# A change to a kernel

A Trainium2 kernel in raw Bass. Each change is traced through the code before it is run; then its result is given, and at the end why.

## The inputs

The reference program's inputs, by name, type and shape:

~~~text
x: float32 [16, 128, 512]
ctx_2048: float32 [16, 128, 512]
L0_xattn_Wq: float32 [512, 128]
L0_xattn_Wkv: float32 [1024, 128]
L0_xattn_Wout: float32 [128, 512]
L0_xattn_bout: float32 [128]
L0_ffn_w_gate: float32 [2048, 512]
L0_ffn_w_up: float32 [2048, 512]
L0_ffn_w_down: float32 [512, 2048]
L1_xattn_Wq: float32 [128, 128]
L1_xattn_bq: float32 [128]
L1_xattn_Wk: float32 [128, 128]
L1_xattn_bk: float32 [128]
L1_xattn_Wv: float32 [128, 128]
L1_xattn_bv: float32 [128]
L1_xattn_Wo: float32 [128, 128]
L1_xattn_bo: float32 [128]
L1_ffn_gate_weight: float32 [32, 512]
L1_ffn_gate_up_proj: float32 [32, 384, 512]
L1_ffn_down_proj: float32 [32, 512, 192]
L1_ffn_similarity: float32 [32, 32]
~~~

## The kernel

This version passes the check below. Parts that the changes do not touch are left out, as marked.

~~~python
import concourse.bass as bass
from concourse import mybir
from contextlib import ExitStack
F32 = mybir.dt.float32
F16 = mybir.dt.float16
BF16 = mybir.dt.bfloat16
U32 = mybir.dt.uint32
I32 = mybir.dt.int32
ACT = mybir.ActivationFunctionType
ALU = mybir.AluOpType
AX = mybir.AxisListType
P = 128
B, S, D = 16, 128, 512
KD = D // P
H = 8
DH0 = 64
DH1 = 16
FF = 2048
NC_ = FF // P
E, TOPK, SEL = 32, 8, 4
# ... lines 21 to 26 stand in the diff
MAGIC = 12582912.0
WS = 64.0
HS = 2.0 ** -10
def block_products(nc, out, pairs, start, stop):
    for n, (a, b) in enumerate(pairs):
        last = nc.tensor.matmul(out, a, b, start=start and n == 0, stop=stop and n == len(pairs) - 1)
    return last
def layer_norm_scales(nc, tag, stats, mv, rstd):
    with ExitStack() as ctx:
        veps = ctx.enter_context(nc.sbuf_tensor(tag + "veps", [P, B], F32))
        root = ctx.enter_context(nc.sbuf_tensor(tag + "root", [P, B], F32))
        t = ctx.enter_context(nc.sbuf_tensor(tag + "newton", [P, B], F32))
        step = ctx.enter_context(nc.semaphore(tag + "ln_step"))
        rooted = ctx.enter_context(nc.semaphore(tag + "ln_rooted"))
        block = ctx.enter_context(nc.Block())
        @block.vector
        def _(dve):
            for b in range(B):
                dve.bn_aggr(mv[:, b, :], stats[:, b, :]).then_inc(step, 1)
            dve.wait_ge(step, B)
            dve.tensor_scalar(veps[:, :], mv[:, :, 1], LN_EPS, None, ALU.add).then_inc(step, 1)
            dve.wait_ge(rooted, 1)
            dve.reciprocal(rstd[:, :], root[:, :]).then_inc(step, 1)
            dve.wait_ge(step, B + 2)
            dve.tensor_tensor(t[:, :], rstd[:, :], rstd[:, :], ALU.mult).then_inc(step, 1)
# ... lines 52 to 54 left out
            dve.tensor_scalar(t[:, :], t[:, :], -0.5, 1.5, ALU.mult, ALU.add).then_inc(step, 1)
            dve.wait_ge(step, B + 5)
            dve.tensor_tensor(rstd[:, :], rstd[:, :], t[:, :], ALU.mult).then_inc(step, 1)
        @block.scalar
        def _(act):
            act.wait_ge(step, B + 1)
            act.activation(root[:, :], veps[:, :], ACT.Sqrt).then_inc(rooted, 1)
def split_weights(nc, tag, items):
    with ExitStack() as ctx:
        loaded = ctx.enter_context(nc.semaphore(tag + "w_loaded"))
        scaled = ctx.enter_context(nc.semaphore(tag + "w_scaled"))
        high = ctx.enter_context(nc.semaphore(tag + "w_high"))
        block = ctx.enter_context(nc.Block())
        @block.sync
        def _(sp):
            for src, raw, _, _ in items:
                sp.dma_start(raw, src).then_inc(loaded, 16)
            sp.wait_ge(loaded, 16 * len(items))
        @block.gpsimd
        def _(pool):
            pool.wait_ge(loaded, 16 * len(items))
            for _, raw, _, _ in items:
                pool.tensor_scalar(raw, raw, WS, None, ALU.mult).then_inc(scaled, 1)
        @block.scalar
        def _(act):
            for n, (_, raw, hi, _) in enumerate(items):
                act.wait_ge(scaled, n + 1)
                act.activation(hi, raw, ACT.Copy).then_inc(high, 1)
        @block.vector
        def _(dve):
            for n, (_, raw, hi, lo) in enumerate(items):
                dve.wait_ge(high, n + 1)
                dve.tensor_tensor(lo, raw, hi, ALU.subtract)
# ... lines 88 to 90 left out
        def _(pool):
            nc.clear_and_free_semaphores(semaphores)
def dynamic(t, i):
    if isinstance(i, int):
        return t[:, i, :]
    return t[:, bass.ds(i, 1), :].rearrange("p a n -> p (a n)")
def need(eng, sem, count):
    if not isinstance(count, int) or count > 0:
        eng.wait_ge(sem, count)
# ... lines 100 to 113 left out
def attention(nc, layer, x_all, stats, mv, rstd, d):
# ... lines 115 to 123 left out
    MR = 64 if L0 else 96
# ... lines 125 to 129 left out
    with ExitStack() as ctx:
        sb = lambda n, s, t: ctx.enter_context(nc.sbuf_tensor(f"a{layer}_{n}", s, t))
        sem = lambda n: semaphores.append(nc.alloc_semaphore(name=f"a{layer}_{n}")) or semaphores[-1]
        ps = lambda n, s: ctx.enter_context(nc.psum_tensor(f"a{layer}_{n}", s, F32))
        if L0:
# ... lines 135 to 138 left out
            with nc.sbuf_tensor("a0_wraw", [P, 3, H * DH0], F32) as raw:
# ... lines 140 to 145 left out
        else:
# ... lines 147 to 153 left out
            with nc.sbuf_tensor("a1_wraw", [P, 5, P], F32) as raw:
# ... lines 155 to 172 left out
        sums = sb("sums", [P, 2, D], F32)
# ... lines 174 to 186 left out
        block = ctx.enter_context(nc.Block())
# ... lines 188 to 254 left out
            def turn(batch):
                n2, n1 = after(batch, 0, 2 * H)[0], after(batch, 0, H)[0]
                if exists(n2):
                    need(sp, inputs_split, n2[0])
                    load_context(n2[0])
                if exists(n1):
                    stack(n1)
# ... lines 262 to 649 left out
        sb = lambda n, s, t: ctx.enter_context(nc.sbuf_tensor("qw_" + n, s, t))
        sem = lambda n: ctx.enter_context(nc.semaphore("qw_" + n))
        raw = sb("raw", [P, 3, N], F32)
        part = sb("part", [P, 3, P], F32)
# ... lines 654 to 657 left out
        loaded, step, one_set, summed = [sem(f"loaded{n}") for n in range(3)], sem("step"), sem("one_set"), sem("summed")
        block = ctx.enter_context(nc.Block())
        @block.sync
        def _(sp):
            for n, name in enumerate(("wgT", "wuT", "wdT")):
                sp.dma_start(raw[:, n, :].rearrange("p (k n) -> p k n", k=N // d[name].shape[1]),
                             d[name].rearrange("(k p) n -> p k n", p=P)).then_inc(loaded[n], 16)
            for n in range(3):
                sp.wait_ge(loaded[n], 16)
        @block.gpsimd
        def _(pool):
            pool.memset(ones[:, :], 1.0).then_inc(one_set, 1)
        @block.tensor
        def _(pe):
            pe.wait_ge(one_set, 1)
            for n in range(3):
                pe.wait_ge(step, 9 * n + 2)
                nc.tensor.matmul(total[:, n:n + 1], ones[:, :], psum_in[:, n:n + 1], start=True, stop=True).then_inc(summed, 1)
# ... lines 676 to 679 left out
                def link(ins):
                    at[0] += 1
                    ins.then_inc(step, 1)
                    dve.wait_ge(step, at[0])
# ... lines 684 to 695 left out
def ternary_ffn(nc, x_all, stats, mv, rstd, ident, d):
    G = 4
    NA, NB = 4, 4
    with ExitStack() as ctx:
        sb = lambda n, s, t: ctx.enter_context(nc.sbuf_tensor("f_" + n, s, t))
        sem = lambda n: ctx.enter_context(nc.semaphore("f_" + n))
# ... lines 702 to 729 left out
        ps_gu = ctx.enter_context(nc.psum_tensor("f_gu", [P, 4, G * P], F32))
        ps_f = ctx.enter_context(nc.psum_tensor("f_f", [P, 4, NA * P], F32))
        const_in, const_set, gmean_set = sem("const_in"), sem("const_set"), sem("gmean_set")
# ... lines 733 to 741 left out
        block = ctx.enter_context(nc.Block())
# ... lines 743 to 747 left out
        def _(sp):
            sp.dma_start(r[:, :], d["had"]).then_inc(const_in, 16)
            sp.dma_start(ident32[:, :], d["ident"]).then_inc(const_in, 16)
            sp.wait_ge(const_in, 32)
        @block.gpsimd
        def _(pool):
            pool.sem_inc(low_done, C2)
            pool.memset(ones[:, :], 1.0).then_inc(const_set, 1)
            pool.memset(magic[:, :], MAGIC).then_inc(const_set, 1)
            pool.wait_ge(const_in, 32)
            pool.tensor_copy(wide(had[:, :, :]), r[:, :]).then_inc(const_set, 1)
            with pool.Fori(0, B // G) as g:
                for a in range(NA):
                    pool.wait_ge(high_done, NA * g + a + 1)
                    pool.tensor_tensor(hl[:, NB * a:NB * a + NB, :], h[:, a % 2, :, :], hh[:, NB * a:NB * a + NB, :],
                                       ALU.subtract).then_inc(low_done, 1)
        @block.tensor
        def _(pe):
# ... lines 766 to 785 left out
            def turn(g, last_turn):
# ... lines 787 to 813 left out
                for t in range(G):
# ... lines 815 to 821 left out
                    for c in range(NC_):
                        last = nc.tensor.transpose(qT_ps[:, c, :], q[:, P * c:P * c + P], ident[:, :])
# ... lines 824 to 836 left out
        def _(act):
# ... lines 838 to 841 left out
            xT = ps_gu[:, 3, :].bitcast(BF16)[:, 0:KD * P].rearrange("p (k n) -> p k n", n=P)
# ... lines 843 to 870 left out
        def _(dve):
# ... lines 872 to 876 left out
            at = [0]
            done = [0]
            def link(ins):
                at[0] += 1
                ins.then_inc(step, 1)
                dve.wait_ge(step, done[0] + at[0])
# ... lines 883 to 903 left out
            def turn(g, last_turn):
# ... lines 905 to 939 left out
                for t in range(G):
# ... lines 941 to 943 left out
                    dve.tensor_scalar(q[:, :], r[:, :], -MAGIC, 127.0, ALU.add, ALU.min).then_inc(q2_ready, 1)
# ... lines 945 to 950 left out
                    dve.scalar_tensor_tensor(xb, ps_gu[:, 2, :], small[:, t % 2, 5:6], xb, ALU.mult, ALU.add).then_inc(y_added, 1)
                    dve.wait_ge(y_added, i + 1 + C)
                    dve.bn_stats(dynamic(stats, i), xb)
                if not last_turn:
                    assert at[0] == STEPS
# ... lines 956 to 959 left out
def mixture_of_experts(nc, x_all, mv, rstd, ident, d, out):
    T = B
    with ExitStack() as ctx:
        sb = lambda n, s, t: ctx.enter_context(nc.sbuf_tensor("m_" + n, s, t))
        xT = sb("xT", [P, 2 * KD, T * P], F16)
        comb = sb("comb", [P, T, E], F32)
# ... lines 966 to 977 stand in the diff
def lower_kept(eng, flags):
    return eng.value_load(flags[0:1, 1:2], min_val=0, max_val=1)
def ahead(e, k):
    n, q, half = e
    return (n + k, (q + k) % 2, half + (q + k) // 2)
def over_tiles(eng, turn):
    for n in range(3):
        turn((n, n % 2, n // 2))
    with eng.Fori(1, B // 2 - 1) as it:
        turn((2 * it + 1, 1, it))
        turn((2 * it + 2, 0, it + 1))
    turn((B - 1, 1, B // 2 - 1))
def scatter_tokens(pool, slot, tokens, table, idx_now, tok_now, set_, scattered, held, first):
    def turn(tile):
        n, q, half = tile
        need(pool, scattered[q], 16 * SEL * half)
        pool.sem_inc(held, 1)
        at = TOPK * n + first
        pool.tensor_copy(idx_now[:, q, :], slot[:, at:at + SEL] if isinstance(n, int) else slot[:, bass.ds(at, SEL)]).then_inc(set_, 1)
        pool.tensor_copy(tok_now[:, q:q + 1], tokens[:, n:n + 1] if isinstance(n, int) else tokens[:, bass.ds(n, 1)]).then_inc(set_, 1)
        need(pool, set_, 2 * n + 2)
        pool.sem_inc(held, 1)
        for k in range(SEL):
            pool.indirect_dma_start(table, bass.IndirectOffsetOnAxis(ap=idx_now[:, q, k:k + 1], axis=0), tok_now[:, q:q + 1], None,
                                    bounds_check=E * CAP - 1, oob_is_err=False).then_inc(scattered[q], 16)
# ... lines 1003 to 1009 stand in the diff
        sem = lambda n: ctx.enter_context(nc.semaphore("r_" + n))
        held = sem("waits_held")
        gw_h, gw_l = sb("gw_h", [P, KD * E], F16), sb("gw_l", [P, KD * E], F16)
        with nc.sbuf_tensor("r_gw_raw", [P, KD * E], F32) as raw:
            split_weights(nc, "r_", [(d["gate_w"], raw[:, :], gw_h[:, :], gw_l[:, :])])
        ident16 = sb("ident16", [P, P], F16)
        ident32 = sb("ident32", [P, P], F32)
        before = sb("before", [P, P], F32)
        before_b, ones_b = sb("before_b", [P, P], BF16), sb("ones_b", [P, P], BF16)
        iota = sb("iota", [P, E], F32)
        logits = sb("logits", [P, T, E], F32)
# ... lines 1021 to 1029 stand in the diff
        with nc.sbuf_tensor("r_xn", [P, 2, D], F32) as xn, nc.sbuf_tensor("r_xs", [P, 2, 2 * D], F16) as xs, \
                nc.psum_tensor("r_t", [P, 2, 2 * KD, P], F16) as ps_t, nc.psum_tensor("r_l", [P, 2, D], F32) as ps_l, nc.Block() as block:
            @block.sync
            def _(sp):
                sp.dma_start(ident32[:, :], d["ident"]).then_inc(const_in, 16)
                sp.dma_start(iota[:, :], d["iota"]).then_inc(const_in, 16)
                sp.dma_start(before[:, :], d["before"]).then_inc(const_in, 16)
# ... lines 1037 to 1059 stand in the diff
                    need(pool, high, n + 1)
                    pool.tensor_tensor(xs[:, q, D:2 * D], xn[:, q, :], xs[:, q, 0:D], ALU.subtract).then_inc(split, 1)
                over_tiles(pool, turn)
            @block.tensor
            def _(pe):
                def logit(tile):
# ... lines 1066 to 1068 left out
                    tok = slice(P * n, P * n + P) if isinstance(n, int) else bass.ds(P * n, P)
                    block_products(nc, ps_l[:, q, 0:E], [(xT[:, s * KD + k, tok], g[:, E * k:E * k + E]) for s in range(2)
                                                         for g in (gw_h, gw_l) for k in range(KD)], True, True).then_inc(logit_done, 1)
                def turn(tile):
                    n, q, _ = tile
                    need(pe, split, n + 1)
                    need(pe, kept, n - 1)
                    for m in range(2 * KD):
                        last = nc.tensor.transpose(ps_t[:, q, m, :], xs[:, q, P * m:P * m + P], ident16[:, :])
                    last.then_inc(tposed, 1)
                    if not (isinstance(n, int) and n == 0):
                        logit(ahead(tile, -1))
                pe.wait_ge(id_set, 1)
# ... lines 1082 to 1084 left out
            def _(act):
                def keep(tile):
# ... lines 1087 to 1089 left out
                    act.activation(xT[:, :, tok], ps_t[:, q, :, :], ACT.Copy).then_inc(kept, 1)
                def turn(tile):
                    n, q, half = tile
                    need(act, normed, n + 1)
                    need(act, tposed, n - 1)
                    need(act, row_stored[q], 16 * half)
                    act.activation(xs[:, q, 0:D], xn[:, q, :], ACT.Copy).then_inc(high, 1)
                    if not (isinstance(n, int) and n == 0):
                        keep(ahead(tile, -1))
# ... lines 1099 to 1101 left out
            def _(dve):
                dve.wait_ge(const_in, 48)
                dve.tensor_copy(ident16[:, :], ident32[:, :]).then_inc(id_set, 1)
                dve.tensor_copy(before_b[:, :], before[:, :])
                dve.memset(ones_b[:, :], 1.0)
                def keep(tile):
                    n, q, _ = tile
                    need(dve, logit_done, n + 1)
                    dve.tensor_scalar(dynamic(logits, n), ps_l[:, q, 0:E], 1 / WS, None, ALU.mult).then_inc(logit_kept, 1)
                def turn(tile):
                    n, q, _ = tile
                    need(dve, split, n - 1)
                    dve.tensor_scalar(xn[:, q, :], dynamic(x_all, n), dynamic(mv, n)[:, 0:1], dynamic(rstd, n), ALU.subtract, ALU.mult).then_inc(normed, 1)
                    if not (isinstance(n, int) and n < 2):
                        keep(ahead(tile, -2))
# ... lines 1117 to 1123 left out
        idx = sb("idx", [P, T, K], U32)
# ... lines 1125 to 1131 left out
        tmp8 = sb("tmp8", [P, T * K, E], F32)
# ... lines 1133 to 1136 left out
        base = sb("base", [P, E], F32)
# ... lines 1138 to 1142 left out
        idx_now, tok_now = sb("idx_now", [P, 2, SEL], U32), sb("tok_now", [P, 2], U32)
        ps_oh = ctx.enter_context(nc.psum_tensor("r_oh", [P, 4, P], F32))
        ps_s = ctx.enter_context(nc.psum_tensor("r_s", [P, 4, P], F32))
        ps_place = ctx.enter_context(nc.psum_tensor("r_ps_place", [P, 2, T, E], F32))
# ... lines 1147 to 1156 stand in the diff
                act.activation(expd[:, :, :], probs[:, :, :], ACT.Exp).then_inc(exp_done, 1)
            @block.gpsimd
            def _(pool):
                pool.wait_ge(slots_made, 1)
                scatter_tokens(pool, slot, tokens, table, idx_now, tok_now, set_upper, scattered_upper, held, 0)
                pool.wait_ge(slots_made, 2)
                pool.wait_ge(flagged, 1)
                with pool.If(lower_kept(pool, flags) > 0):
                    scatter_tokens(pool, slot, tokens, table, idx_now, tok_now, set_lower, scattered_lower, held, SEL)
            @block.tensor
            def _(pe):
                def count(part):
                    pe.wait_ge(masked, part + 1)
# ... lines 1170 to 1173 left out
                    block_products(nc, ps_count[:, part, 0:E], [(ones_b[:, :], mask[:, part, t, :]) for t in range(T)], True, True).then_inc(counted, 1)
                count(0)
                pe.wait_ge(oh_ready, 1)
                for g in range(T // 4):
                    if g > 0:
                        pe.wait_ge(oht_kept, g)
                    for t in range(4):
                        last = nc.tensor.transpose(ps_oh[:, t, :], onehot[:, K * (4 * g + t) + SEL:K * (4 * g + t) + K, :].rearrange("p k e -> p (k e)"),
                                                   ident32[:, :])
                    last.then_inc(oht, 1)
# ... lines 1184 to 1186 left out
                    for t in range(4):
                        last = nc.tensor.matmul(ps_s[:, t, :], ohT[:, 4 * g + t, :], simb[:, :, :].rearrange("p k e -> p (k e)"), start=True, stop=True)
                    last.then_inc(sim_done, 1)
                count(1)
            @block.vector
            def _(dve):
                at = [0]
                def link(ins):
                    at[0] += 1
                    ins.then_inc(step, 1)
                    dve.wait_ge(step, at[0])
# ... lines 1198 to 1217 left out
                for t in range(T):
                    last = dve.max(top[:, t, :], probs[:, t, :])
                link(last)
                for t in range(T):
                    last = dve.max_index(idx[:, t, :], top[:, t, :], probs[:, t, :])
# ... lines 1223 to 1237 left out
                dve.tensor_copy(slot8[:, :, 0:SEL], v4(slot_f[:, :])).then_inc(slots_made, 1)
# ... lines 1239 to 1258 left out
                dve.tensor_copy(mask[:, 1, :, :], place[:, :, :]).then_inc(masked, 1)
                link(dve.tensor_scalar(away[:, :], eq[:, :], -NO_SLOT, NO_SLOT, ALU.mult, ALU.add))
                dve.wait_ge(counted, 2)
# ... lines 1262 to 1265 left out
                dve.tensor_copy(slot8[:, :, SEL:K], v4(slot_f[:, :])).then_inc(slots_made, 1)
                link(dve.tensor_reduce(flags_f[:, 1:2], counts[:, 1, :], AX.X, ALU.max))
                link(dve.tensor_tensor(counts[:, 0, :], counts[:, 0, :], counts[:, 1, :], ALU.add))
                link(dve.tensor_reduce(flags_f[:, 0:1], counts[:, 0, :], AX.X, ALU.max))
                link(dve.tensor_scalar(flags_f[:, 1:2], flags_f[:, 1:2], 0.5, None, ALU.is_ge))
                link(dve.tensor_scalar(flags_f[:, 0:1], flags_f[:, 0:1], float(CAP), None, ALU.is_le))
                dve.tensor_copy(flags[:, :], flags_f[0:1, :]).then_inc(flagged, 1)
                for j in range(SEL):
                    link(dve.tensor_tensor(eq[:, :], cand[:, j, :], best[:, :], ALU.is_equal))
                    link(dve.tensor_tensor(eq[:, :], eq[:, :], rem[:, :], ALU.mult))
                    link(dve.tensor_tensor(rem[:, :], rem[:, :], eq[:, :], ALU.subtract))
                    link(dve.tensor_reduce(moved[:, :], v4(eq[:, :]), AX.X, ALU.add))
# ... lines 1278 to 1285 stand in the diff
    WD = 2 * D
    with ExitStack() as ctx:
        sb = lambda n, s, t: ctx.enter_context(nc.sbuf_tensor("s_" + n, s, t))
        sem = lambda n: ctx.enter_context(nc.semaphore("s_" + n))
# ... lines 1290 to 1297 stand in the diff
        h_h = sb("h_h", [P, 2, 2, CAP], F16)
        h_l = sb("h_l", [P, 2, CAP], F16)
        y = sb("y", [P, 2, SB, D], F32)
        ps_gu = ctx.enter_context(nc.psum_tensor("s_gu", [P, 3, D], F32))
        ps_t = ctx.enter_context(nc.psum_tensor("s_t", [P, 2, 2 * KD, P], F16))
        ps_y = ctx.enter_context(nc.psum_tensor("s_ps_y", [P, 2, D], F32))
        ident16 = sb("ident16", [P, P], F16)
        ident32 = sb("ident32", [P, P], F32)
        (held, h_zero, id_in, id_set, gu_high, dn_high, gu_split, dn_split, tposed, kept_act, kept_dve, gu_done, silued, h_made,
# ... lines 1307 to 1313 stand in the diff
                turn((n, n, 0))
            with eng.Fori(1, E // 2 - 2) as it:
                for q in range(2):
                    turn((2 * it + q, q, it))
            for n in range(E - 4, E):
                turn((n, n % 2, n // 2))
        def is_expert(e):
            return not isinstance(e[0], int) or 0 <= e[0] < E
        @block.sync
        def _(sp):
            with sp.If(slots_suffice(sp, flags) > 0):
                def load_indices(e):
# ... lines 1326 to 1331 stand in the diff
                    dn = d["dnT"][n] if isinstance(n, int) else d["dnT"][bass.ds(n, 1), :, :].rearrange("a k n -> (a k) n")
                    sp.dma_start(raw[:, q, 0:GU].rearrange("p (k n) -> p k n", k=KD), gu.rearrange("(k p) n -> p k n", p=P)).then_inc(loaded[q], 16)
# ... lines 1334 to 1344 stand in the diff
                        need(sp, gathered[n1[1]], 16 * SB * (n1[2] + 1))
                        load_indices(n3)
                    if is_expert(n2):
# ... lines 1348 to 1355 stand in the diff
                load_weights((0, 0, 0))
                load_weights((1, 1, 0))
# ... lines 1358 to 1367 stand in the diff
            with pool.If(slots_suffice(pool, flags) > 0):
                def gather(e):
# ... lines 1370 to 1375 stand in the diff
                                                bounds_check=B * P - 1, oob_is_err=False).then_inc(gathered[q], 16)
                def turn(e):
                    n, q, _ = e
                    if is_expert(ahead(e, 2)):
                        gather(ahead(e, 2))
                    need(pool, h_made, n + 1)
                    need(pool, y_done, SB * (n - 1))
                    pool.sem_inc(held, 1)
# ... lines 1384 to 1393 stand in the diff
                def transposes(e):
                    n, q, half = e
                    need(pe, gathered[q], 16 * SB * (half + 1))
                    for j in range(SB):
                        if j == 0:
                            need(pe, kept_act, 2 * n)
                        elif j == 1:
                            need(pe, kept_dve, n)
                        else:
                            need(pe, kept_act, 2 * n + 1)
                        for m in range(2 * KD):
                            last = nc.tensor.transpose(ps_t[:, (SB * q + j) % 2, m, :], xg[:, q, j, P * m:P * m + P], ident16[:, :])
                        last.then_inc(tposed, 1)
                def gate_up(e):
                    n, q, _ = e
                    need(pe, gu_split, n + 1)
                    need(pe, kept_act, 2 * n + 2)
                    need(pe, kept_dve, n + 1)
                    need(pe, h_made, n)
                    for m in range(3):
                        pairs = []
                        for k in range(KD):
                            w = slice(k * 2 * DFF + P * m, k * 2 * DFF + P * m + P)
                            pairs += [(gu_h[:, q, w], xT[:, q, k, :]), (gu_h[:, q, w], xT[:, q, KD + k, :]), (gu_l[:, q, w], xT[:, q, k, :])]
                        block_products(nc, ps_gu[:, m, 0:CAP], pairs, True, True).then_inc(gu_done, 1)
# ... lines 1419 to 1430 left out
                def turn(e):
                    gate_up(e)
                    if is_expert(ahead(e, 1)):
                        transposes(ahead(e, 1))
                    if is_expert(ahead(e, -1)):
                        down(ahead(e, -1))
                pe.wait_ge(id_set, 1)
# ... lines 1438 to 1441 left out
        def _(act):
            with act.If(slots_suffice(act, flags) > 0):
                def gate_up_high(e):
                    n, q, half = e
# ... lines 1446 to 1452 left out
                def keep(e):
                    n, q, _ = e
                    for j in range(2):
                        need(act, tposed, SB * n + j + 1)
                        act.activation(xT[:, q, :, P * j:P * j + P], ps_t[:, (SB * q + j) % 2, :, :], ACT.Copy).then_inc(kept_act, 1)
                def turn(e):
                    n, q, _ = e
                    if is_expert(ahead(e, 1)):
                        gate_up_high(ahead(e, 1))
                    need(act, gu_done, 3 * n + 1)
                    act.activation(sg[:, 0, :], ps_gu[:, 0, 0:CAP], ACT.Silu, scale=1 / WS)
                    need(act, gu_done, 3 * n + 2)
                    act.activation(sg[LO, 1, :], ps_gu[0:DB, 1, 0:CAP], ACT.Silu, scale=1 / WS).then_inc(silued, 1)
                    if is_expert(ahead(e, 1)):
                        keep(ahead(e, 1))
                        down_high(ahead(e, 1))
# ... lines 1469 to 1473 left out
        def _(dve):
            with dve.If(slots_suffice(dve, flags) > 0):
# ... lines 1476 to 1481 left out
                    need(dve, dn_high, n + 1)
                    dve.scalar_tensor_tensor(dn_l[:, q, :], raw[:, q, GU:GU + WD], WS, dn_h[:, q, :], ALU.mult, ALU.subtract).then_inc(dn_split, 1)
                def keep(e):
# ... lines 1485 to 1496 stand in the diff
                        gate_up_low(ahead(e, 1))
                    need(dve, silued, n + 1)
                    need(dve, h_split, n)
                    need(dve, h_stacked, n)
                    dve.scalar_tensor_tensor(h[LO, 1, :], ps_gu[LO, 1, 0:CAP], 1 / WS, sg[LO, 1, :], ALU.mult, ALU.mult)
                    need(dve, gu_done, 3 * n + 3)
# ... lines 1503 to 1508 stand in the diff
                    dve.tensor_tensor(h_h[0:DB, q, 1, :], h[LO, 1, :], h_h[LO, q, 1, :], ALU.subtract).then_inc(h_stacked, 1)
                    if is_expert(ahead(e, 1)):
                        down_low(ahead(e, 1))
                dve.wait_ge(id_in, 16)
                dve.tensor_copy(ident16[:, :], ident32[:, :]).then_inc(id_set, 1)
                dve.wait_ge(h_zero, 1)
# ... lines 1515 to 1583 stand in the diff
    NS = U * TG
    DB = DFF - P
    LO = slice(P - DB, P)
    GU = KD * 2 * DFF
    with ExitStack() as ctx:
        sb = lambda n, s, t: ctx.enter_context(nc.sbuf_tensor("e_" + n, s, t))
        sem = lambda n: ctx.enter_context(nc.semaphore("e_" + n))
        waits_held = sem("waits_held")
        raw = sb("raw", [P, GU + 2 * D], F32)
        w_h, w_l = sb("w_h", [P, U, GU + 2 * D], F16), sb("w_l", [P, U, GU + 2 * D], F16)
# ... lines 1594 to 1596 left out
        ps_gu = ctx.enter_context(nc.psum_tensor("e_gu", [P, 6, D], F32))
        ps_y = ctx.enter_context(nc.psum_tensor("e_y", [P, 2, D], F32))
        raw_zero, loaded, highed, w_split = sem("raw_zero"), sem("loaded"), sem("highed"), sem("w_split")
        gu_done, silued, h_made, h_high, h_split, y_done, y_added, stored = (sem(n) for n in (
            "gu_done", "silued", "h_made", "h_high", "h_split", "y_done", "y_added", "stored"))
        C2, C_Y = 2, 8
        block = ctx.enter_context(nc.Block())
        @block.sync
        def _(sp):
            with sp.If(slots_suffice(sp, flags) < 1):
                sp.wait_ge(raw_zero, 2)
                def load(e):
                    gu = d["guT"][e] if isinstance(e, int) else d["guT"][bass.ds(e, 1), :, :].rearrange("a k n -> (a k) n")
                    dn = d["dnT"][e] if isinstance(e, int) else d["dnT"][bass.ds(e, 1), :, :].rearrange("a k n -> (a k) n")
                    sp.dma_start(raw[:, 0:GU].rearrange("p (k n) -> p k n", k=KD), gu.rearrange("(k p) n -> p k n", p=P)).then_inc(loaded, 16)
                    sp.dma_start(raw[:, GU:GU + D], dn[0:P, :]).then_inc(loaded, 16)
                    sp.dma_start(raw[LO, GU + D:GU + 2 * D], dn[P:DFF, :]).then_inc(loaded, 16)
# ... lines 1614 to 1617 left out
                sp.wait_ge(loaded, 48 * E)
                sp.wait_ge(y_added, E * T + C2)
                for q in range(4):
                    sp.dma_start(out[4 * q:4 * q + 4, :, :].rearrange("b p n -> p b n"), x_all[:, 4 * q:4 * q + 4, :]).then_inc(stored, 16)
                sp.wait_ge(stored, 64)
# ... lines 1623 to 1639 left out
        def _(pe):
            with pe.If(slots_suffice(pe, flags) < 1):
                pe.sem_inc(y_done, C_Y)
                def gate_up(n, s):
# ... lines 1644 to 1647 left out
                    for m in range(3):
# ... lines 1649 to 1653 left out
                        last = block_products(nc, ps_gu[:, 3 * p + m, :], pairs, True, True)
# ... lines 1655 to 1681 left out
                def turn(it, last):
                    for s in range(NS):
                        n = NS * it + s
                        act.wait_ge(gu_done, n + 1)
                        p = s % 2
                        act.activation(sg[:, p, 0, :], ps_gu[:, 3 * p, :], ACT.Silu, scale=1 / WS)
                        act.activation(sg[LO, p, 1, :], ps_gu[0:DB, 3 * p + 1, :], ACT.Silu, scale=1 / WS).then_inc(silued, 1)
                        if s % TG == 1 and not (last and s // TG == U - 1):
                            u = s // TG
                            weight_highs(U * it + u + 1, (u + 1) % U)
# ... lines 1692 to 1696 left out
        def _(dve):
            with dve.If(slots_suffice(dve, flags) < 1):
# ... lines 1699 to 1704 left out
                def add(n, s):
                    for t in range(4):
                        tile = TG * (s % TG) + t
                        dve.wait_ge(y_done, 4 * n + t + 1 + C_Y)
                        e = expert[0] + s // TG
                        w = comb[:, tile, e:e + 1] if isinstance(e, int) else comb[:, tile, bass.ds(e, 1)]
                        dve.scalar_tensor_tensor(x_all[:, tile, :], ps_y[:, t % 2, :], w, x_all[:, tile, :], ALU.mult, ALU.add).then_inc(y_added, 1)
# ... lines 1712 to 1731 left out
def build(nc, d, out):
    with ExitStack() as ctx:
        sb = lambda n, s, t: ctx.enter_context(nc.sbuf_tensor(n, s, t))
        x_all = sb("x_all", [P, B, D], F32)
        stats = sb("stats", [P, B, 6], F32)
        mv = sb("mv", [P, B, 2], F32)
        rstd = sb("rstd", [P, B], F32)
        ident = sb("ident", [P, P], BF16)
        x_loaded = [ctx.enter_context(nc.semaphore(f"x_loaded{q}")) for q in range(4)]
        with nc.sbuf_tensor("ident_f", [P, P], F32) as ident_f, nc.semaphore("id_loaded") as id_loaded, nc.Block() as block:
            @block.sync
            def _(sp):
                sp.dma_start(ident_f[:, :], d["ident"]).then_inc(id_loaded, 16)
                for q in range(4):
                    sp.dma_start(x_all[:, 4 * q:4 * q + 4, :], d["x"][4 * q:4 * q + 4, :, :].rearrange("b p n -> p b n")).then_inc(x_loaded[q], 16)
                for q in range(4):
                    sp.wait_ge(x_loaded[q], 16)
            @block.vector
            def _(dve):
                dve.wait_ge(id_loaded, 16)
                dve.tensor_copy(ident[:, :], ident_f[:, :])
                for b in range(B):
                    if b % 4 == 0:
                        dve.wait_ge(x_loaded[b // 4], 16)
                    dve.bn_stats(stats[:, b, :], x_all[:, b, :])
# ... lines 1757 to 1768 left out
    half = DH1 // 2
# ... lines 1770 to 1794 left out
    arr["iota"] = np.tile(np.arange(E, dtype=np.float32), (P, 1))
# ... lines 1796 to 1814 left out
~~~

## The check

Each version is built for the chip and then run in the instruction-level simulator with its race detector on. The run must end, and the outputs must be finite and agree with the reference within bounds. A version can fail by a data race, a semaphore race, a deadlock, NaN or inf, wrong values, a read of memory that it has not written, or a refusal by the build. The simulator fills memory that was never written with NaN and refuses most reads of bytes that still belong to an earlier tile.

## Change 1, to the kernel above

~~~diff
--- before.py
+++ after.py
@@ -21,6 +21,7 @@
 SB = 3
 CAP = SB * P
 NO_SLOT = 2.0 ** 20
+ROW = 2 * D + 2 * E
 DFF = 192
 LN_EPS = 1e-5
 Q_EPS = 1e-5
@@ -966,12 +967,12 @@
         w8 = sb("w8", [P, T * TOPK], F32)
         slot = sb("slot", [P, T * TOPK], U32)
         flags = sb("flags", [1, 2], I32)
-        rows = nc.dram_tensor("m_rows", (T * P, 2 * D), F16, kind="Internal").ap()
+        rows = nc.dram_tensor("m_rows", (T * P, ROW), F16, kind="Internal").ap()
         table = nc.dram_tensor("m_table", (E * CAP, 1), U32, kind="Internal").ap()
-        y_slots = nc.dram_tensor("m_y", (E * CAP, D), F32, kind="Internal").ap()
-        route(nc, xT, comb, w8, slot, flags, rows, table, x_all, mv, rstd, ident, d)
-        experts_on_slots(nc, flags, rows, table, y_slots, d)
-        combine_slots(nc, flags, w8, slot, y_slots, x_all, out)
+        sums = nc.dram_tensor("m_sums", (T * P + CAP, D), F32, kind="Internal").ap()
+        route(nc, xT, comb, w8, slot, flags, rows, table, sums, x_all, mv, rstd, ident, d)
+        experts_on_slots(nc, flags, rows, comb, table, sums, d)
+        copy_sums(nc, flags, sums, out)
         experts_on_all(nc, flags, xT, comb, x_all, d, out)
 def slots_suffice(eng, flags):
     return eng.value_load(flags[0:1, 0:1], min_val=0, max_val=1)
@@ -1003,7 +1004,7 @@
     over_tiles(pool, turn)
     for q in range(2):
         pool.wait_ge(scattered[q], 16 * SEL * (B // 2))
-def route(nc, xT, comb, w8, slot, flags, rows, table, x_all, mv, rstd, ident, d):
+def route(nc, xT, comb, w8, slot, flags, rows, table, sums, x_all, mv, rstd, ident, d):
     T, K = B, TOPK
     with ExitStack() as ctx:
         sb = lambda n, s, t: ctx.enter_context(nc.sbuf_tensor("r_" + n, s, t))
@@ -1021,9 +1022,10 @@
         simb = sb("simb", [P, 4, E], F32)
         simd = sb("simd", [P, P], F32)
         tokens = sb("tokens", [P, T], U32)
-        zeros = sb("zeros", [P, E * CAP // P], U32)
-        const_in, sim_zero, sim_in, id_set, table_zeroed, pool_set = (sem(n) for n in (
-            "const_in", "sim_zero", "sim_in", "id_set", "table_zeroed", "pool_set"))
+        empty = sb("empty", [P, E, SB], U32)
+        spare = sb("spare", [P, SB, D], F32)
+        const_in, sim_zero, sim_in, id_set, table_zeroed, pool_set, sums_set = (sem(n) for n in (
+            "const_in", "sim_zero", "sim_in", "id_set", "table_zeroed", "pool_set", "sums_set"))
         normed, high, split, tposed, kept, logit_done, logit_kept = (sem(n) for n in (
             "normed", "high", "split", "tposed", "kept", "logit_done", "logit_kept"))
         row_stored = [sem("row_stored0"), sem("row_stored1")]
@@ -1037,23 +1039,28 @@
                 sp.wait_ge(sim_zero, 1)
                 for k in range(4):
                     sp.dma_start(simb[E * k:E * k + E, k, :], d["sim"]).then_inc(sim_in, 16)
-                sp.wait_ge(pool_set, 1)
-                sp.dma_start(table.rearrange("(p n) o -> p (n o)", p=P), zeros[:, :]).then_inc(table_zeroed, 16)
+                sp.wait_ge(pool_set, 2)
+                sp.dma_start(table.rearrange("(e p j) o -> p e (j o)", p=P, j=SB), empty[:, :, :]).then_inc(table_zeroed, 16)
+                sp.dma_start(sums[T * P:T * P + CAP, :].rearrange("(p j) n -> p j n", j=SB), spare[:, :, :]).then_inc(sums_set, 16)
+                for n in range(T):
+                    sp.dma_start(sums[P * n:P * n + P, :], x_all[:, n, :]).then_inc(sums_set, 16)
                 def turn(tile):
                     n, q, _ = tile
                     need(sp, split, n + 1)
-                    dst = rows[P * n:P * n + P, :] if isinstance(n, int) else rows[bass.ds(P * n, P), :]
+                    dst = rows[P * n:P * n + P, 0:2 * D] if isinstance(n, int) else rows[bass.ds(P * n, P), 0:2 * D]
                     sp.dma_start(dst, xs[:, q, :]).then_inc(row_stored[q], 16)
                 over_tiles(sp, turn)
                 sp.wait_ge(sim_in, 64)
                 sp.wait_ge(const_in, 48)
                 sp.wait_ge(table_zeroed, 16)
+                sp.wait_ge(sums_set, 16 * (T + 1))
                 for q in range(2):
                     sp.wait_ge(row_stored[q], 16 * T // 2)
             @block.gpsimd
             def _(pool):
                 pool.memset(simb[:, :, :], 0.0).then_inc(sim_zero, 1)
-                pool.memset(zeros[:, :], 0).then_inc(pool_set, 1)
+                pool.memset(spare[:, :, :], 0.0).then_inc(pool_set, 1)
+                pool.iota(empty[:, :, :], [[0, E], [1, SB]], base=T * P, channel_multiplier=SB).then_inc(pool_set, 1)
                 pool.iota(tokens[:, :], [[P, T]], base=0, channel_multiplier=1)
                 def turn(tile):
                     n, q, _ = tile
@@ -1147,10 +1154,15 @@
         ps_count = ctx.enter_context(nc.psum_tensor("r_ps_count", [P, 2, D], F32))
         step, exp_in, exp_done, oh_ready, oht, oht_kept, sim_done, sims_kept = (sem(n) for n in (
             "step", "exp_in", "exp_done", "oh_ready", "oht", "oht_kept", "sim_done", "sims_kept"))
-        masked, counted, slots_made, flagged, set_upper, set_lower = (sem(n) for n in (
-            "masked", "counted", "slots_made", "flagged", "set_upper", "set_lower"))
+        masked, counted, slots_made, flagged, set_upper, set_lower, weighed, weights_stored = (sem(n) for n in (
+            "masked", "counted", "slots_made", "flagged", "set_upper", "set_lower", "weighed", "weights_stored"))
         scattered_upper, scattered_lower = [sem("su0"), sem("su1")], [sem("sl0"), sem("sl1")]
         with nc.Block() as block:
+            @block.sync
+            def _(sp):
+                sp.wait_ge(weighed, 1)
+                sp.dma_start(rows[:, 2 * D:ROW].rearrange("(t p) n -> p t n", p=P), comb[:, :, :].bitcast(F16)).then_inc(weights_stored, 16)
+                sp.wait_ge(weights_stored, 16)
             @block.scalar
             def _(act):
                 act.wait_ge(exp_in, 1)
@@ -1278,8 +1290,8 @@
                     link(dve.tensor_tensor(w_tk[:, :, j], moved[:, :], weights[:, :, j], ALU.add))
                 link(dve.tensor_scalar(w8[:, :], w8[:, :], 1 / WS, None, ALU.mult))
                 link(dve.tensor_tensor(tmp8[:, :, :], onehot[:, :, :], over(w8[:, :], E), ALU.mult))
-                link(dve.tensor_reduce(comb[:, :, :], tmp8[:, :, :].rearrange("p (t k) e -> p t e k", k=K), AX.X, ALU.add))
-def experts_on_slots(nc, flags, rows, table, y_slots, d):
+                dve.tensor_reduce(comb[:, :, :], tmp8[:, :, :].rearrange("p (t k) e -> p t e k", k=K), AX.X, ALU.add).then_inc(weighed, 1)
+def experts_on_slots(nc, flags, rows, comb, table, sums, d):
     DB = DFF - P
     LO = slice(P - DB, P)
     GU = KD * 2 * DFF
@@ -1290,8 +1302,9 @@
         raw = sb("raw", [P, 2, GU + WD], F32)
         gu_h, gu_l = sb("gu_h", [P, 2, GU], F16), sb("gu_l", [P, 2, GU], F16)
         dn_h, dn_l = sb("dn_h", [P, 2, WD], F16), sb("dn_l", [P, 2, WD], F16)
-        idx = sb("idx", [P, 2, SB], U32)
-        xg = sb("xg", [P, 2, SB, 2 * D], F16)
+        idx, dest = sb("idx", [P, 2, SB], U32), sb("dest", [P, 2, SB], U32)
+        share = sb("share", [P, 2, SB], F32)
+        xg = sb("xg", [P, 2, SB, ROW], F16)
         xT = sb("xT", [P, 2, 2 * KD, CAP], F16)
         sg = sb("sg", [P, 2, CAP], F32)
         h = sb("h", [P, 2, CAP], F32)
@@ -1307,7 +1320,8 @@
          h_high, h_split, h_stacked, y_done, y_copied) = (sem(n) for n in (
              "held h_zero id_in id_set gu_high dn_high gu_split dn_split tposed kept_act kept_dve gu_done silued h_made "
              "h_high h_split h_stacked y_done y_copied").split())
-        idx_in, loaded, gathered, y_stored = ([sem(f"{n}{q}") for q in range(2)] for n in ("idx_in", "loaded", "gathered", "y_stored"))
+        idx_in, dest_in, loaded, gathered, y_sent = ([sem(f"{n}{q}") for q in range(2)] for n in ("idx_in", "dest_in", "loaded", "gathered", "y_sent"))
+        rows_clear, shared = sem("rows_clear"), sem("shared")
         block = ctx.enter_context(nc.Block())
         def over_experts(eng, turn):
             for n in (0, 1):
@@ -1326,6 +1340,11 @@
                     n, q, _ = e
                     src = table[CAP * n:CAP * n + CAP, :] if isinstance(n, int) else table[bass.ds(CAP * n, CAP), :]
                     sp.dma_start(idx[:, q, :], src.rearrange("(p j) o -> p (j o)", j=SB)).then_inc(idx_in[q], 16)
+                def load_places(e):
+                    n, q, half = e
+                    need(sp, y_sent[q], 16 * SB * half)
+                    src = table[CAP * n:CAP * n + CAP, :] if isinstance(n, int) else table[bass.ds(CAP * n, CAP), :]
+                    sp.dma_start(dest[:, q, :], src.rearrange("(p j) o -> p (j o)", j=SB)).then_inc(dest_in[q], 16)
                 def load_weights(e):
                     n, q, _ = e
                     gu = d["guT"][n] if isinstance(n, int) else d["guT"][bass.ds(n, 1), :, :].rearrange("a k n -> (a k) n")
@@ -1334,11 +1353,6 @@
                     sp.dma_start(raw[:, q, GU:GU + D], dn[0:P, :]).then_inc(loaded[q], 16)
                     for at in (0, P - DB):
                         sp.dma_start(raw[at:at + DB, q, GU + D:GU + WD], dn[P:DFF, :]).then_inc(loaded[q], 16)
-                def store(e):
-                    n, q, _ = e
-                    need(sp, y_copied, SB * n + SB)
-                    dst = y_slots[CAP * n:CAP * n + CAP, :] if isinstance(n, int) else y_slots[bass.ds(CAP * n, CAP), :]
-                    sp.dma_start(dst.rearrange("(p j) n -> p (j n)", j=SB), y[:, q, :, :].rearrange("p j n -> p (j n)")).then_inc(y_stored[q], 16)
                 def turn(e):
                     n1, n2, n3 = ahead(e, 1), ahead(e, 2), ahead(e, 3)
                     if is_expert(n3):
@@ -1348,8 +1362,7 @@
                         need(sp, gu_split, e[0] + 1)
                         need(sp, dn_split, e[0] + 1)
                         load_weights(n2)
-                    if is_expert(ahead(e, -1)):
-                        store(ahead(e, -1))
+                    load_places(e)
                 load_indices((0, 0, 0))
                 load_indices((1, 1, 0))
                 sp.dma_start(ident32[:, :], d["ident"]).then_inc(id_in, 16)
@@ -1358,10 +1371,10 @@
                 sp.wait_ge(gathered[0], 16 * SB)
                 load_indices((2, 0, 1))
                 over_experts(sp, turn)
-                store((E - 1, 1, E // 2 - 1))
                 for q in range(2):
-                    sp.wait_ge(y_stored[q], 16 * E // 2)
+                    sp.wait_ge(y_sent[q], 16 * SB * (E // 2))
                     sp.wait_ge(idx_in[q], 16 * E // 2)
+                    sp.wait_ge(dest_in[q], 16 * E // 2)
                     sp.wait_ge(loaded[q], 64 * E // 2)
         @block.gpsimd
         def _(pool):
@@ -1370,6 +1383,7 @@
                     n, q, half = e
                     need(pool, idx_in[q], 16 * half + 16)
                     need(pool, tposed, SB * (n - 1))
+                    need(pool, shared, n - 1)
                     pool.sem_inc(held, 1)
                     for j in range(SB):
                         pool.indirect_dma_start(xg[:, q, j, :], None, rows, bass.IndirectOffsetOnAxis(ap=idx[:, q, j:j + 1], axis=0),
@@ -1384,10 +1398,25 @@
                     pool.tensor_copy(h_h[:, q, :, :], h[:, :, :]).then_inc(h_high, 1)
                     need(pool, h_high, n + 1)
                     pool.tensor_tensor(h_l[:, q, :], h[:, 0, :], h_h[:, q, 0, :], ALU.subtract).then_inc(h_split, 1)
+                    if is_expert(ahead(e, -1)):
+                        send(ahead(e, -1))
+                def send(e):
+                    n, q, half = e
+                    need(pool, dest_in[q], 16 * half + 16)
+                    _, before_q, before_half = ahead(e, -1)
+                    need(pool, y_sent[before_q], 16 * SB * (before_half + 1))
+                    for j in range(SB):
+                        need(pool, y_copied, SB * n + j + 1)
+                        pool.sem_inc(held, 1)
+                        pool.indirect_dma_start(sums, bass.IndirectOffsetOnAxis(ap=dest[:, q, j:j + 1], axis=0), y[:, q, j, :], None,
+                                                compute_op=ALU.add).then_inc(y_sent[q], 16)
                 pool.memset(h[:, 1, :], 0.0).then_inc(h_zero, 1)
+                pool.memset(xg[:, :, :, :].rearrange("p q j n -> p (q j n)").bitcast(F32), 0.0).then_inc(rows_clear, 1)
+                pool.wait_ge(rows_clear, 1)
                 gather((0, 0, 0))
                 gather((1, 1, 0))
                 over_experts(pool, turn)
+                send((E - 1, 1, E // 2 - 1))
         @block.tensor
         def _(pe):
             with pe.If(slots_suffice(pe, flags) > 0):
@@ -1485,12 +1514,20 @@
                     n, q, _ = e
                     need(dve, tposed, SB * n + SB)
                     dve.tensor_copy(xT[:, q, :, 2 * P:3 * P], ps_t[:, (SB * q + 2) % 2, :, :]).then_inc(kept_dve, 1)
+                def keep_shares(e):
+                    n, q, half = e
+                    need(dve, gathered[q], 16 * SB * (half + 1))
+                    need(dve, y_copied, SB * (n - 1))
+                    shares = xg[:, q, :, :].bitcast(F32)
+                    at = slice(D + n, D + n + 1) if isinstance(n, int) else bass.ds(D + n, 1)
+                    dve.tensor_copy(share[:, q, :], shares[:, :, at].rearrange("p j o -> p (j o)")).then_inc(shared, 1)
                 def copy_out(e):
                     n, q, half = e
-                    need(dve, y_stored[q], 16 * half)
+                    need(dve, shared, n + 1)
+                    need(dve, y_sent[q], 16 * SB * half)
                     for j in range(SB):
                         need(dve, y_done, SB * n + j + 1)
-                        dve.tensor_copy(y[:, q, j, :], ps_y[:, (SB * q + j) % 2, :]).then_inc(y_copied, 1)
+                        dve.tensor_scalar(y[:, q, j, :], ps_y[:, (SB * q + j) % 2, :], share[:, q, j:j + 1], None, ALU.mult).then_inc(y_copied, 1)
                 def turn(e):
                     n, q, _ = e
                     if is_expert(ahead(e, 1)):
@@ -1503,6 +1540,7 @@
                     dve.scalar_tensor_tensor(h[:, 0, :], ps_gu[:, 2, 0:CAP], 1 / WS, sg[:, 0, :], ALU.mult, ALU.mult).then_inc(h_made, 1)
                     if is_expert(ahead(e, 1)):
                         keep(ahead(e, 1))
+                        keep_shares(ahead(e, 1))
                     if is_expert(ahead(e, -1)):
                         copy_out(ahead(e, -1))
                     need(dve, h_high, n + 1)
@@ -1515,69 +1553,20 @@
                 gate_up_low((0, 0, 0))
                 down_low((0, 0, 0))
                 keep((0, 0, 0))
+                keep_shares((0, 0, 0))
                 over_experts(dve, turn)
                 copy_out((E - 1, 1, E // 2 - 1))
-def combine_slots(nc, flags, w8, slot, y_slots, x_all, out):
+def copy_sums(nc, flags, sums, out):
     with ExitStack() as ctx:
-        sb = lambda n, s, t: ctx.enter_context(nc.sbuf_tensor("c_" + n, s, t))
-        sem = lambda n: ctx.enter_context(nc.semaphore("c_" + n))
-        idx_now = sb("idx_now", [P, 2, SEL], U32)
-        yg = sb("yg", [P, 2, SEL, D], F32)
-        held, cleared, stored = sem("held"), sem("cleared"), sem("stored")
-        idx_set, partial, added = ([sem(n + "_lower"), sem(n + "_upper")] for n in ("idx_set", "partial", "added"))
-        gathered = [[sem(f"gathered{part}{q}") for q in range(2)] for part in range(2)]
+        stored = ctx.enter_context(nc.semaphore("c_stored"))
         block = ctx.enter_context(nc.Block())
-        LOWER, UPPER = 0, 1
-        @block.gpsimd
-        def _(pool):
-            with pool.If(slots_suffice(pool, flags) > 0):
-                def gather(part, first):
-                    def turn(tile):
-                        n, q, half = tile
-                        need(pool, added[part], n - 1)
-                        pool.sem_inc(held, 1)
-                        src = slot[:, TOPK * n + first:TOPK * n + first + SEL] if isinstance(n, int) else slot[:, bass.ds(TOPK * n + first, SEL)]
-                        pool.tensor_copy(idx_now[:, q, :], src).then_inc(idx_set[part], 1)
-                        need(pool, idx_set[part], n + 1)
-                        pool.sem_inc(held, 1)
-                        for k in range(SEL):
-                            pool.indirect_dma_start(yg[:, q, k, :], None, y_slots, bass.IndirectOffsetOnAxis(ap=idx_now[:, q, k:k + 1], axis=0),
-                                                    bounds_check=E * CAP - 1, oob_is_err=False).then_inc(gathered[part][q], 16)
-                    over_tiles(pool, turn)
-                with pool.If(lower_kept(pool, flags) > 0):
-                    pool.memset(yg[:, :, :, :], 0.0).then_inc(cleared, 1)
-                    pool.wait_ge(cleared, 1)
-                    gather(LOWER, SEL)
-                    pool.wait_ge(added[LOWER], B)
-                gather(UPPER, 0)
-        @block.vector
-        def _(dve):
-            with dve.If(slots_suffice(dve, flags) > 0):
-                def add(part, first):
-                    def turn(tile):
-                        n, q, half = tile
-                        need(dve, gathered[part][q], 16 * SEL * (half + 1))
-                        for k in range(SEL):
-                            at = TOPK * n + first + k
-                            w = w8[:, at:at + 1] if isinstance(n, int) else w8[:, bass.ds(at, 1)]
-                            if k > 0:
-                                need(dve, partial[part], (SEL - 1) * n + k)
-                            dve.scalar_tensor_tensor(dynamic(x_all, n), yg[:, q, k, :], w, dynamic(x_all, n), ALU.mult, ALU.add).then_inc(
-                                added[part] if k == SEL - 1 else partial[part], 1)
-                    over_tiles(dve, turn)
-                with dve.If(lower_kept(dve, flags) > 0):
-                    add(LOWER, SEL)
-                add(UPPER, 0)
         @block.sync
         def _(sp):
             with sp.If(slots_suffice(sp, flags) > 0):
-                def turn(tile):
-                    n = tile[0]
-                    need(sp, added[UPPER], n + 1)
-                    dst = out[n, :, :] if isinstance(n, int) else out[bass.ds(n, 1), :, :].rearrange("a p n -> p (a n)")
-                    sp.dma_start(dst, dynamic(x_all, n)).then_inc(stored, 16)
-                over_tiles(sp, turn)
-                sp.wait_ge(stored, 16 * B)
+                for q in range(4):
+                    part = sums[B * P // 4 * q:B * P // 4 * q + B * P // 4, :]
+                    sp.dma_start(out[4 * q:4 * q + 4, :, :].rearrange("b p n -> (b p) n"), part).then_inc(stored, 16)
+                sp.wait_ge(stored, 64)
 def experts_on_all(nc, flags, xT, comb, x_all, d, out):
     T, TG = B, 4
     U = 2
~~~

### Trace

1. Hunks in order.
 - Constants: `ROW = 2*D + 2*E` = 1088 F16.
 - Driver: `rows` widens to (2048, 1088). `sums` (2432, 512) F32 replaces `y_slots`. `copy_sums` replaces `combine_slots`.
 - `route` allocations: `zeros` becomes `empty` [P,32,3] U32. `spare` [P,3,512] F32 and semaphore `sums_set` are added.
 - `route` sync and gpsimd: `table` is filled from `empty`, `sums` from `spare` and `x_all`. `pool_set` now counts 2.
 - `route` second block: a new sync body stores `comb` into `rows[:, 2*D:ROW]`, with `weighed` and `weights_stored`.
 - Last DVE line of `route`: `link` becomes an increment of `weighed`.
 - `experts_on_slots` buffers: `dest`, `share` and a wider `xg`. Semaphores: `dest_in`, `y_sent`, `rows_clear`, `shared`.
 - Sync: `load_places` replaces `store`.
 - Gpsimd: `gather` gains a `shared` wait. `send` accumulates into `sums`. `xg` is cleared at the start.
 - Vector: `keep_shares` is added, and `copy_out` multiplies by `share`.
 - `copy_sums`: four DMAs from `sums` to `out`.

2. Do the table's defaults keep their accesses in bounds? The iota gives 2048 + 3p + j for every e. The view `"(e p j) o -> p e (j o)"` puts that at slot 384e + 3p + j. Values reach 2048 + 381 + 2 = 2431, the last row of `sums`. The gather is bounded by `B * P - 1` = 2047 and drops them. The scatter lands them on 384 distinct spare rows, so no index repeats within one DMA.

3. Are the dropped rows of `xg` ever unwritten? `pool.memset(xg...)` covers 2*3*1088 F16 = 6528 elements, or 3264 F32 words. `pool.wait_ge(rows_clear, 1)` stands before the first gather. Later stale rows hold finite data of an earlier expert. This closes.

4. Fill of `sums`. The sync engine waits for `pool_set` at 2, which both the `spare` memset and the `empty` iota must reach. Then one DMA plus 16 more increment `sums_set`, and the block waits for `16 * (T + 1)` = 272, the full total. The printed part of `route` only reads `x_all`. Nothing overlaps.

5. Weights in `rows`. `comb` [P,16,32] F32 bitcasts to [P,16,64] F16, and the destination is p, t, 64. The DMA waits for `weighed`, which the writing `tensor_reduce` increments. The token part fills columns 0:1024 in the earlier block, whose sync ends on `row_stored`. Read back as F32, `xg` rows are 544 long and expert n sits at 512 + n, as `slice(D + n, D + n + 1)` says. Scale: `w8` is multiplied by `1 / WS` before `comb` is made, and `dn_l` uses WS, so `share` times `ps_y` has the scale that `experts_on_all` uses.

6. Accumulation order. `send(n)` waits for `y_sent[before_q]` at 48*(before_half+1). For n=0 `before` is (-1,1,-1), the count is 0, and `need` skips it. For n=1 the wait is `y_sent[0]` >= 48, and for n=2 it is `y_sent[1]` >= 48. The Trainium skill's DMA page says an accumulating DMA must wait for the semaphore of an earlier one on the same bytes, and this wait does so across experts. Inside one expert the three DMAs name different tokens or spare rows. The full 48 is waited for each time, and no later DMA on that semaphore can be issued before the wait: `send(n+2)` needs `dest_in` and `y_copied`, which themselves follow `y_sent[q]` at 48*half.

7. `dest` reuse. `load_places(n)` waits for `y_sent[q]` >= 48*half, so `send(n-2)` has ended before the overwrite. For n=0 and 1 that is 0. At n=2 it needs `send(0)`, which is in pool turn 1. That in turn needs `y_copied` >= 1, 2, 3 from DVE turn 1. Whether DVE turn 1 gets that far is the next question.

8. DVE turns by hand. The only increments of `y_copied` in the printed code are in `copy_out`, three per expert, with no starting offset: the old `store` waited for `SB * n + SB`, which is 3 for expert 0.
 - Prologue: `keep_shares((0,0,0))` needs 3*(-1), skipped. `shared` = 1.
 - Turn 0: `keep_shares(1)` needs `y_copied` >= 3*(1-1) = 0, skipped. `shared` = 2. `ahead(e,-1)` is expert -1, so there is no `copy_out`. `y_copied` stays 0.
 - Turn 1: after `h_made`, `keep(2)` runs, then `keep_shares(2)`. Its line `need(dve, y_copied, SB * (n - 1))` with n=2 waits for 3. `y_copied` is 0. `copy_out(0)`, which would make it 3, is the next statement on the same DVE queue: `if is_expert(ahead(e, -1)): copy_out(ahead(e, -1))`.

9. Could the threshold be reached some other way? The VectorE queue is in order, and its sequencer holds at the wait. No other engine's printed line increments `y_copied`. In general, turn m asks for 3m, while turns up to m-1 have delivered copies for experts 0..m-2, that is 3(m-1). The shortfall is three at every m >= 1. Slot `share[:, 0, :]` does still belong to expert 0 at that point, so the wait names the right hazard but stands ahead of its own producer.

10. Effect on the other engines. Pool turn 1 waits in `send(0)` for `y_copied` 1. Sync turn 2 waits in `load_places` for `y_sent[0]` 48. PE starts `down(0)` in its turn 1, and stops inside it. Every chain ends at the DVE wait.

11. Is the branch entered? `slots_suffice` is true when the largest count is at most 384. With 2048 tokens and at most eight picks over 32 experts, the mean is 512 if all picks are kept, and 256 for the upper four. Many lower picks are dropped by the similarity step, whose lines are partly left out. The slot path is the one being reworked and is presumably exercised.

12. Remaining places. `copy_sums` reads 512 rows per DMA from 512q and `out[4q:4q+4]` takes the same count, so the wait of 64 is right. `xg` grows by 768 bytes, `dest` and `share` by 24 each, and `spare` is 6144 bytes; this growth is small. `tensor_scalar` with one PSUM input and an SBUF [P,1] scalar is legal on VectorE. The accumulate is issued from gpsimd, as SWDGE requires.

13. Weighing. The data layout, scaling and accumulate order hold. The self-wait in DVE turn 1 is certain on every schedule once the slot branch runs, and nothing found earlier fails first. The forecast is a deadlock at `keep_shares(2)`, with `y_copied` at 0 and 3 awaited.

Verdict before the run: it deadlocks (chance of passing: 3 in 100).

### Result

The version produced NaN or inf.

~~~text
NonfiniteError: m_comb has 239 nan elements, 0.182342529296875%
~~~

## Trying a fix

The message counts 239 NaN elements in `m_comb`. 239 is 0.182342529296875% of 131072, twice the 128 * 16 * 32 = 65536 F32 weights, so the buffer was read as F16. Only the new store's `comb[:, :, :].bitcast(F16)` does that: a low mantissa half can have the bit pattern of an F16 NaN. Step 5 checked the layout, not the values under that view. The F16 gather into `xg` has the same slip. A repair can move rows as F32: two finite F16 values never form an F32 NaN, since the upper half keeps its exponent below all ones. Changing only the store would leave the gather. The NaN also stopped the run before the deadlock of step 8, so `copy_out` must precede `keep_shares`.

~~~diff
--- before.py
+++ after.py
@@ -22,5 +22,5 @@
 CAP = SB * P
 NO_SLOT = 2.0 ** 20
-ROW = 2 * D + 2 * E
+ROW = D + E
 DFF = 192
 LN_EPS = 1e-5
@@ -968,5 +968,5 @@
         slot = sb("slot", [P, T * TOPK], U32)
         flags = sb("flags", [1, 2], I32)
-        rows = nc.dram_tensor("m_rows", (T * P, ROW), F16, kind="Internal").ap()
+        rows = nc.dram_tensor("m_rows", (T * P, ROW), F32, kind="Internal").ap()
         table = nc.dram_tensor("m_table", (E * CAP, 1), U32, kind="Internal").ap()
         sums = nc.dram_tensor("m_sums", (T * P + CAP, D), F32, kind="Internal").ap()
@@ -1048,6 +1048,6 @@
                     n, q, _ = tile
                     need(sp, split, n + 1)
-                    dst = rows[P * n:P * n + P, 0:2 * D] if isinstance(n, int) else rows[bass.ds(P * n, P), 0:2 * D]
-                    sp.dma_start(dst, xs[:, q, :]).then_inc(row_stored[q], 16)
+                    dst = rows[P * n:P * n + P, 0:D] if isinstance(n, int) else rows[bass.ds(P * n, P), 0:D]
+                    sp.dma_start(dst, xs[:, q, :].bitcast(F32)).then_inc(row_stored[q], 16)
                 over_tiles(sp, turn)
                 sp.wait_ge(sim_in, 64)
@@ -1162,5 +1162,5 @@
             def _(sp):
                 sp.wait_ge(weighed, 1)
-                sp.dma_start(rows[:, 2 * D:ROW].rearrange("(t p) n -> p t n", p=P), comb[:, :, :].bitcast(F16)).then_inc(weights_stored, 16)
+                sp.dma_start(rows[:, D:ROW].rearrange("(t p) n -> p t n", p=P), comb[:, :, :]).then_inc(weights_stored, 16)
                 sp.wait_ge(weights_stored, 16)
             @block.scalar
@@ -1305,5 +1305,5 @@
         idx, dest = sb("idx", [P, 2, SB], U32), sb("dest", [P, 2, SB], U32)
         share = sb("share", [P, 2, SB], F32)
-        xg = sb("xg", [P, 2, SB, ROW], F16)
+        xg = sb("xg", [P, 2, SB, ROW], F32)
         xT = sb("xT", [P, 2, 2 * KD, CAP], F16)
         sg = sb("sg", [P, 2, CAP], F32)
@@ -1412,5 +1412,5 @@
                                                 compute_op=ALU.add).then_inc(y_sent[q], 16)
                 pool.memset(h[:, 1, :], 0.0).then_inc(h_zero, 1)
-                pool.memset(xg[:, :, :, :].rearrange("p q j n -> p (q j n)").bitcast(F32), 0.0).then_inc(rows_clear, 1)
+                pool.memset(xg[:, :, :, :].rearrange("p q j n -> p (q j n)"), 0.0).then_inc(rows_clear, 1)
                 pool.wait_ge(rows_clear, 1)
                 gather((0, 0, 0))
@@ -1432,5 +1432,5 @@
                             need(pe, kept_act, 2 * n + 1)
                         for m in range(2 * KD):
-                            last = nc.tensor.transpose(ps_t[:, (SB * q + j) % 2, m, :], xg[:, q, j, P * m:P * m + P], ident16[:, :])
+                            last = nc.tensor.transpose(ps_t[:, (SB * q + j) % 2, m, :], xg[:, q, j, :].bitcast(F16)[:, P * m:P * m + P], ident16[:, :])
                         last.then_inc(tposed, 1)
                 def gate_up(e):
@@ -1519,5 +1519,5 @@
                     need(dve, gathered[q], 16 * SB * (half + 1))
                     need(dve, y_copied, SB * (n - 1))
-                    shares = xg[:, q, :, :].bitcast(F32)
+                    shares = xg[:, q, :, :]
                     at = slice(D + n, D + n + 1) if isinstance(n, int) else bass.ds(D + n, 1)
                     dve.tensor_copy(share[:, q, :], shares[:, :, at].rearrange("p j o -> p (j o)")).then_inc(shared, 1)
@@ -1541,7 +1541,8 @@
                     if is_expert(ahead(e, 1)):
                         keep(ahead(e, 1))
-                        keep_shares(ahead(e, 1))
                     if is_expert(ahead(e, -1)):
                         copy_out(ahead(e, -1))
+                    if is_expert(ahead(e, 1)):
+                        keep_shares(ahead(e, 1))
                     need(dve, h_high, n + 1)
                     dve.tensor_tensor(h_h[0:DB, q, 1, :], h[LO, 1, :], h_h[LO, q, 1, :], ALU.subtract).then_inc(h_stacked, 1)
~~~

Every transfer of weights now carries F32, and `transpose` views only finite token bytes as F16. Row bytes stay at 2176, and expert n stays at word `D + n`. In turn n, `copy_out` brings `y_copied` to 3n before `keep_shares` asks for 3n, while `shared` already holds the n that `copy_out` needs. The remaining risk lies in code not yet reached: the race detector may object to three accumulating scatters in flight on `sums`, or a bitcast may be refused. Chance of passing: 74 in 100.

The patched version passed the check.

The pass confirms that the F32 rows end the NaN report and that the patched order ends. It does not show that the old order hung: no run tested the `keep_shares` move alone, and nothing was run on a chip. The F32 views move the same bytes, so they only quiet the check. No run tested a changed store with the F16 gather kept, so the fault of the gather is read from the code. The wait in `keep_shares` stays; by recount, the move puts it after the `copy_out` that meets it. No part of the change is given up.

## Why change 1 failed

The check tests values in the dtype of the access, and half of an F32 word need not be a finite F16. Before the change `rows` held only the tokens from `xs`, finite F16 values, while the weights stayed in `w8` as F32 scalars of `combine_slots`.

The Trainium skill's DMA page calls the default operation a memcpy and treats a cast as a case of differing dtypes. Both sides were F16, so a chip would copy the bits unharmed: checker only.

The trace in hindsight. Step 5 checked the shape, order, wait and scale of the `comb` store but took its F16 view as harmless. The check fails a version by "NaN or inf", and the message shows that it also tests an intermediate tensor. `.bitcast(F16)` on real F32 weights showed the risk before the run. Step 13's "nothing found earlier fails first" falls with it. Step 3's "finite data" holds for the weights in `xg` as F32 words, not under the F16 type that `xg` had.

Steps 8 and 9 hold by recount, though the failing run stopped before that hang.

Step 10 is wrong about the sync engine. In turn 2 it stops earlier, at `need(sp, dn_split, e[0] + 1)` for 3, since `down_low` for expert 2 comes after the blocked DVE wait.

To carry over. When a change moves F32 data through a DMA under an F16 bitcast and the checker tests values for finiteness, ask whether every half-word is a finite F16. Carrying finite F16 pairs as F32 words is the safe direction.
